# A change to a kernel

A Trainium2 kernel in raw Bass. Each change is traced through the code before it is run; then its result is given, and at the end why.

## The inputs

From the reference program:

~~~python
kernel_name = 'mk_lm_tower_d1_tok_ids512_r4_e1dd5a'
~~~

The reference program's inputs, by name, type and shape:

~~~text
x: int32 [16, 256]
L0_tok_pos_table: float32 [512, 128]
L0_tok_nest_table: float32 [16, 128]
L0_tok_seg_table: float32 [8, 128]
L0_tok_W: float32 [384, 128]
L0_attn_w_qkv: float32 [1536, 128]
L0_attn_w_out: float32 [128, 512]
L0_attn_b_out: float32 [128]
L0_attn_proj: float32 [64, 64]
L0_ffn_Wg: float32 [128, 8]
L0_ffn_bg: float32 [8]
L0_ffn_W1: float32 [8, 128, 512]
L0_ffn_b1: float32 [8, 512]
L0_ffn_W2: float32 [8, 512, 128]
L0_ffn_b2: float32 [8, 128]
~~~

## The kernel

This version passes the check below. Parts that the changes do not touch are left out, as marked.

~~~python
import struct
from contextlib import ExitStack
import concourse.bass as bass
from concourse import mybir
class Steps:
    def __init__(self, eng, sem):
        self.eng, self.sem, self.count = eng, sem, 0
    def done(self, instruction):
        self.add(instruction)
        self.wait()
    def add(self, instruction):
        instruction.then_inc(self.sem, 1)
# ... lines 13 to 16 left out
    def wait(self):
        self.eng.wait_ge(self.sem, self.count)
# ... lines 19 to 28 left out
def wait(eng, sem, count):
    if not isinstance(count, int) or count > 0:
        eng.wait_ge(sem, count)
def lm_tower_kernel(nc, x, pos_table, nest_table, seg_table, tok_w, w_qkv, w_out, b_out, proj,
# ... lines 33 to 41 left out
    B, S = x.shape
# ... lines 43 to 45 left out
    TILES = B * S // P
# ... lines 47 to 54 left out
    TOP = 2
# ... lines 56 to 60 left out
    CHOICES = TOP * B * S
# ... lines 62 to 71 left out
    HALF = SEQS // 2
# ... lines 73 to 82 left out
    assert TOP * EARLY_SEQS * S // P - E + 1 >= EARLY
    SUMMED = 2 * EARLY_SEQS
    SUMMED_BY = TOP * EARLY_SEQS * S // P + E
# ... lines 86 to 89 left out
    def live(n, count=SEQS):
        return not isinstance(n, int) or 0 <= n < count
# ... lines 92 to 135 left out
    with ctx:
# ... lines 137 to 143 left out
        before = sb("before", [P, P], bf16)
# ... lines 145 to 147 left out
        token_at = sb("token_at", [P, TILES - SUMMED, P])
# ... lines 149 to 161 left out
        token_id = sb("token_id", [P, TILES])
# ... lines 163 to 221 left out
        h = sb("h", [P, TILES, DX])
# ... lines 223 to 230 left out
        chosen = sb("chosen", [P, 2, TOP, E])
        chosen_at = sb("chosen_at", [P, 2, TOP, E])
# ... lines 233 to 235 left out
        row_id = sb("row_id", [P, 3, 2, TOP], i32)
# ... lines 237 to 273 left out
        Y_LAST = (TILES - SUMMED) // Y_TILES
        Y_SUMS = SUMMED // Y_TILES
        SUM_FROM, SUM_EVERY, SUM_EARLY = SUMMED_BY + 5, 2, 3
        y_sum = sb("y_sum", [P, TOP, SUMMED, D])
        y_last = y_sum[:, :, 0:TILES - SUMMED, :]
# ... lines 279 to 358 left out
        s_slots = [sem(f"rows_in_slots{a}") for a in range(2)]
# ... lines 360 to 394 left out
        y_at = [y_dram[k * B * S:(k + 1) * B * S, :].rearrange("(p t) d -> p t d", p=P) for k in range(TOP)]
# ... lines 396 to 398 left out
        def read_sum(eng, n):
# ... lines 400 to 405 left out
            for k in range(TOP):
# ... lines 407 to 410 left out
        def zero_last(eng):
            for k in range(TOP):
                eng.dma_start(y_at[k][:, SUMMED:TILES, :], y_last[:, 0, :, :]).then_inc(s_y_zero, 16)
# ... lines 414 to 430 left out
        def _(sp):
# ... lines 432 to 469 left out
            for a in range(2):
                sp.wait_ge(s_slots[a], 16 * 2 * TOP * EARLY_SEQS // 2)
# ... lines 472 to 493 left out
            for a in range(2):
                sp.wait_ge(s_late[a], 16 * 2 * TOP * (SEQS - EARLY_SEQS) // 2)
# ... lines 496 to 503 left out
        def _(pool):
# ... lines 505 to 548 left out
            nc.gpsimd.iota(token_id[:, :], [[1, TILES]], base=0, channel_multiplier=TILES,
                           allow_small_or_imprecise_dtypes=True)
            nc.gpsimd.iota(token_at[:, :, :], [[1, TILES - SUMMED], [TILES, P]], base=SUMMED, channel_multiplier=0,
# ... lines 552 to 606 left out
            def scatter(p, a, first=0, last=2 * TOP, changed=None):
# ... lines 608 to 615 left out
                for j, k in [(n // TOP, n % TOP) for n in range(first, last)]:
                    nc.gpsimd.indirect_dma_start(
                        slots_dram[:, :], bass.IndirectOffsetOnAxis(row_id[:, place_of(p, a), j, k:k + 1], 0),
                        rows[:, place_of(p, a), j, :], None)\
                        .then_inc(s_late[a] if p >= EARLY_SEQS else s_slots[a], 16)
            def sequence(p, a, half):
# ... lines 622 to 634 left out
            def place_y(n, a, i, experts):
                if not live(n, PLACED):
                    return
                if isinstance(n, int) and n == EARLY - 1:
                    pool.wait_ge(s_y_zero, 16 * TOP)
# ... lines 640 to 652 left out
            for n in range(2 * TOP):
# ... lines 654 to 657 left out
            for n in range(2 * TOP):
# ... lines 659 to 663 left out
        def _(act):
# ... lines 665 to 669 left out
            act.dma_start(out_rows[:, :], w_out[:, :]).then_inc(s_att_w, 16)
            act.dma_start(gate_w[:, :], w_gate[:, :]).then_inc(s_gate_w, 16)
            act.dma_start(gate_b[:, :], b_gate.rearrange("(o d) -> o d", o=1).to_broadcast([P, E])).then_inc(s_gate_w, 16)
            act.dma_start(bias_col[:, :], b_out.rearrange("(d o) -> d o", o=1)).then_inc(s_gate_w, 16)
            def table_mid(n):
                act.wait_ge(s_tab_one, n + 1)
                nc.scalar.activation(qkv_table[0:2 * SLOT, n, :], rest_one[:, n, :], ACT.Copy).then_inc(s_tab_mid, 1)
            def table_low(n):
                act.wait_ge(s_tab_two, n + 1)
                nc.scalar.activation(qkv_table[0:SLOT, n, :], rest_two[:, n, :], ACT.Copy).then_inc(s_tab_out, 1)
            act.wait_ge(s_t1, 1)
            nc.scalar.activation(rows_T[:, :], ps_q[:, 0:2 * P + 2 * TR], ACT.Copy).then_inc(s_t1c, 1)
            act.wait_ge(s_t1, 2)
            nc.scalar.activation(proj_T[:, :], ps_k[:, 0:P], ACT.Copy).then_inc(s_t1c, 1)
            act.wait_ge(s_zT, 1)
            nc.scalar.activation(zT[:, :], ps_ln[:, 0:TR + 2 * P], ACT.Copy).then_inc(s_zTc, 1)
            act.wait_ge(s_gate_p, 1)
            nc.scalar.activation(gate_c[:, :], ps_k[:, 0:E], ACT.Copy).then_inc(s_gate_c, 1)
            act.wait_ge(s_wT, 1)
            nc.scalar.activation(w_in[:, 0, :], ps_out[:, 0, :], ACT.Copy, scale=DH ** -0.5).then_inc(s_w_in, 1)
            act.wait_ge(s_wT, 2)
            nc.scalar.activation(w_in[:, 1, :], ps_out[:, 1, :], ACT.Copy).then_inc(s_w_in, 1)
            act.wait_ge(s_tab, 1)
            nc.scalar.activation(qkv_table[:, 0, :], ps_oy[0:TR, :], ACT.Copy).then_inc(s_tab_hi, 1)
            act.wait_ge(s_wT, 3)
            nc.scalar.activation(w_in[:, 2, :], ps_v[:, :], ACT.Copy).then_inc(s_w_in, 1)
            act.wait_ge(s_tab, 2)
            nc.scalar.activation(qkv_table[:, 1, :], ps_qT[0:TR, :], ACT.Copy).then_inc(s_tab_hi, 1)
            table_mid(0)
            table_mid(1)
            table_low(0)
            table_low(1)
            act.wait_ge(s_tab, 3)
            nc.scalar.activation(qkv_table[:, 2, :], ps_out[0:TR, 0, :], ACT.Copy).then_inc(s_tab_hi, 1)
            table_mid(2)
            act.wait_ge(s_out_T, 1)
            nc.scalar.activation(out_w[:, :, 0:D], ps_qT[:, :], ACT.Copy).then_inc(s_out_w, 1)
            nc.scalar.activation(out_w[:, :, D:DX], ps_oy[:, 0:HC * E].rearrange("p (c e) -> p c e", c=HC), ACT.Copy)\
                .then_inc(s_out_w, 1)
            def k_exp(t, b, a):
                act.wait_ge(s_ks, t + 1)
                nc.scalar.activation(k_prime[:, a, :], k_prime[:, a, :], ACT.Exp, scale=rstd[:, b, a:a + 1])\
                    .then_inc(s_kp, 1)
            def v_copy(t, p, b, a):
                act.wait_ge(s_v, t + 1)
                wait(act, s_c, t - 1)
                act.wait_ge(s_norm, p + 1)
                nc.scalar.activation(v_ones[:, a, :, 0:DH], ps_v[:, :].rearrange("p (h d) -> p h d", h=HEADS),
                                     ACT.Copy, scale=rstd[:, b, a:a + 1]).then_inc(s_vo, 1)
            def qT_exp(t, a):
                act.wait_ge(s_qT, t + 1)
                wait(act, s_o, t - 1)
                nc.scalar.activation(qT[:, a, :, :], ps_qT[:, :], ACT.Exp).then_inc(s_qTr, 1)
            def context_copy(t, a):
                act.wait_ge(s_c, t + 1)
                nc.scalar.activation(context[0:DH, a, :, 0, :], ps_ctx[0:DH], ACT.Copy)
                nc.scalar.activation(context[DH:P, a, :, 1, :], ps_ctx[DH:P], ACT.Copy).then_inc(s_cr, 1)
            def oT_copy(t, a):
                act.wait_ge(s_oT, t + 1)
                nc.scalar.activation(oT[:, a, :, :], ps_oy[:, :], ACT.Copy).then_inc(s_oTr, 1)
            def y_copy(t):
                act.wait_ge(s_y, t + 1)
                nc.scalar.activation(h[:, t, :], ps_oy[:, 0:DX], ACT.Copy).then_inc(s_h2, 1)
            def normalize_second(p, a):
                act.wait_ge(s_shift, p + 1)
                for k in range(2):
                    last = nc.scalar.activation(rows[:, place_of(p, a), k, 0:D], h[:, 2 * p + k, 0:D], ACT.Identity, bias=shift2[:, 1 - a, k:k + 1],
                                                scale=rstd[:, 1 - a, 2 + k:3 + k])
                last.then_inc(s_xhat2, 1)
            def exps_of(p, a):
                act.wait_ge(s_below, p + 1)
                at = place_of(p, a)
                for k in range(2):
                    nc.scalar.activation(rows[:, at, k, D:D + E], below[:, k, :], ACT.Exp,
                                         accum_out=rows[:, at, k, WEIGHT_AT:WEIGHT_AT + 1])
                nc.scalar.activation(rows[:, at, :, SECOND_AT], below_second[:, :], ACT.Exp).then_inc(s_exps, 1)
            def row_places(p, a):
                act.wait_ge(s_mask, p + 1)
                for k in range(2):
                    last = nc.scalar.activation(rows[:, place_of(p, a), k, PLACE_AT:ROW], chosen[:, k, 1, :], ACT.Identity,
# ... lines 750 to 787 stand in the diff
            row_places(SEQS - 3, 1)
            act.wait_ge(s_b1, 1)
            nc.scalar.activation(b1_T[:, :], ps_b1, ACT.Copy).then_inc(s_b1r, 1)
            act.wait_ge(s_b1r, 1)
            def slot_tile(n, a, i, experts):
                if live(n + 1, FTILES):
                    act.wait_ge(s_sT, n + 2)
                    nc.scalar.activation(sT[:, (a + 1) % 2, :], ps_slot[:, 0:P], ACT.Copy).then_inc(s_sTr, 1)
                if live(n, FTILES):
                    act.wait_ge(s_up[0], n + 1)
                    wait(act, s_down, n - 1)
                    for c in BLOCKS[0]:
                        last = nc.scalar.activation(hT[:, a % 2, c, :], ps_up[a % 2][0][:, c * P:c * P + P], ACT.Relu,
                                                    bias=b1_T[:, bass.ds(experts[0] * FC + c, 1)])
                    last.then_inc(s_hid[0], 1)
                if live(n - 2, FTILES):
                    b = (a - 2) % RING
                    act.wait_ge(s_yb, n - 1)
                    if live(n - 2 - RING, FTILES):
                        act.wait_ge(s_placed[b], 16 * (i if b == a - 2 else i - 1))
                    nc.scalar.activation(y[:, b, :], y_biased[:, b % 2, :], ACT.Copy,
                                         scale=slot_w[:, b, :]).then_inc(s_yr, 1)
            act.wait_ge(s_groups, 1)
            early = EarlyTiles(act, slot_tile, group_experts, s_groups)
            early.load()
            oT_copy(TILES - 1, 1)
            early.until(1)
            y_copy(TILES - 1)
            early.until(2)
            act.wait_ge(s_late[0], 16 * 2 * TOP)
            normalize_second(SEQS - 2, 0)
            early.until(7)
            exps_of(SEQS - 2, 0)
            row_places(SEQS - 2, 0)
            early.until(8)
            normalize_second(SEQS - 1, 1)
            early.until(14)
            exps_of(SEQS - 1, 1)
            row_places(SEQS - 1, 1)
            early.rest()
            slot_tiles(act, slot_tile, groups=group_experts)
            read_last(act, 1)
            write_last(act, 0)
        @block.vector
        def _(dve):
            step = Steps(dve, s_vec)
            nc.vector.memset(idle[:, :], 0.0).then_inc(s_idle, 1)
            step.done(nc.vector.memset(zeros[:, :], 0.0))
            dve.wait_ge(s_tok, 16)
            step.done(nc.vector.tensor_scalar(other[:, :], tokens[:, :], 39990, None, ALU.is_gt))
            step.done(nc.vector.tensor_tensor_scan(seg_count[:, :], other[:, :], zeros[:, :], 0.0, ALU.add, ALU.add))
            step.done(nc.vector.tensor_scalar(seg_int[:, :], seg_count[:, :], NSEG - 1, None, ALU.bitwise_and))
            nc.vector.tensor_scalar(segments[:, :], seg_int[:, :], float(NNEST), None, ALU.add).then_inc(s_ids, 1)
            step.done(nc.vector.tensor_scalar(fall[:, :], tokens[:, :], 40, None, ALU.is_equal))
            for code, op in ((123, ALU.add), (91, ALU.add), (41, ALU.subtract), (125, ALU.add), (93, ALU.add)):
                step.done(nc.vector.scalar_tensor_tensor(fall[:, :], tokens[:, :], code, fall[:, :], ALU.is_equal, op))
            dve.wait_ge(s_tok_w, 16)
            step.done(nc.vector.tensor_reduce(tok_sum[:, :], tok_rows[:, :, :], AX.X, ALU.add))
            step.done(nc.vector.tensor_scalar(tok_mean[:, :], tok_sum[:, :], 1.0 / D, None, ALU.mult))
            nc.vector.tensor_tensor(tok_c[:, :, :], tok_rows[:, :, :], tok_mean[:, :, None].to_broadcast([P, 3, D]),
                                    ALU.subtract).then_inc(s_tok_c, 1)
            step.done(nc.vector.tensor_tensor_scan(depth[:, :], fall[:, :], zeros[:, :], 0.0, ALU.add, ALU.add))
            step.done(nc.vector.tensor_tensor_scan(ceiling[:, :], depth[:, :], zeros[:, :], 0.0, ALU.max, ALU.max))
            step.done(nc.vector.tensor_tensor(depth[:, :], ceiling[:, :], depth[:, :], ALU.subtract))
            nc.vector.tensor_scalar(nesting[:, :], depth[:, :], float(NNEST - 1), 0.0, ALU.min, ALU.max)\
                .then_inc(s_ids, 1)
            def split_table(parts, whole, one, two):
                step.done(nc.vector.tensor_copy(parts, whole))
                step.done(nc.vector.tensor_tensor(one, whole[0:2 * SLOT], parts[0:2 * SLOT], ALU.subtract))
                step.done(nc.vector.tensor_copy(parts[0:2 * SLOT], one))
                step.done(nc.vector.tensor_tensor(two, one[0:SLOT], parts[0:SLOT], ALU.subtract))
                return nc.vector.tensor_copy(parts[0:SLOT], two)
            def rest_of_qkv(n, whole):
                dve.wait_ge(s_tab_hi, n + 1)
                nc.vector.tensor_tensor(rest_one[:, n, :], whole[0:2 * SLOT], qkv_table[0:2 * SLOT, n, :], ALU.subtract)\
                    .then_inc(s_tab_one, 1)
            def last_rest_of_qkv(n):
                dve.wait_ge(s_tab_mid, n + 1)
                nc.vector.tensor_tensor(rest_two[:, n, :], rest_one[0:SLOT, n, :], qkv_table[0:SLOT, n, :], ALU.subtract)\
                    .then_inc(s_tab_two, 1)
# ... lines 868 to 894 left out
            def embed(p, a):
                dve.wait_ge(s_emb, p + 1)
                half = 0 if p < HALF else 1
                nc.vector.tensor_tensor(h[:, 2 * p:2 * p + 2, :], ps_ln[:, 0:2 * DX].rearrange("p (a d) -> p a d", a=2),
                                        pos_part[:, half:half + 1, :].to_broadcast([P, 2, DX]), ALU.add).then_inc(s_h, 1)
# ... lines 900 to 942 left out
            def choose(p):
                wait(dve, s_row_at, p)
                return step.add(nc.vector.tensor_tensor(
                    chosen[:, :, :, :], expert_id[:, None, None, :].to_broadcast([P, 2, TOP, E]),
                    top_id[:, :, 0:TOP, None].to_broadcast([P, 2, TOP, E]), ALU.is_equal))
# ... lines 948 to 957 left out
            def rows_of_choices():
                return step.add(nc.vector.tensor_tensor(chosen_at[:, :, :, :], chosen[:, :, :, :],
                                                 row_at[:, :, None, :].to_broadcast([P, 2, TOP, E]), ALU.mult))
            def give_rows(p, a):
                nc.vector.tensor_reduce(row_id[:, place_of(p, a), :, :], chosen_at[:, :, :, :], AX.X, ALU.max).then_inc(s_id, 1)
            def even(p, a):
                t = 2 * p
                more, q_more, choice = live(t + 1, TILES), live(t + 2, TILES), live(p - 3)
# ... lines 966 to 1003 left out
            def odd(p, a):
                t = 2 * p + 1
                more, q_more = live(t + 1, TILES), live(t + 2, TILES)
# ... lines 1007 to 1168 left out
            def sequence(p, a, half):
# ... lines 1170 to 1192 left out
            def slot_tile(n, a, i, experts):
# ... lines 1194 to 1222 left out
                if isinstance(n, int) and n >= SUM_FROM and (n - SUM_FROM) % SUM_EVERY == 0:
                    add = (n - SUM_FROM) // SUM_EVERY
                    if add < TOP * SUM_EARLY:
                        add_y(add // TOP, add % TOP)
# ... lines 1227 to 1233 left out
            def add_y(c, k):
                if k == 0:
                    dve.wait_ge(s_read[c], 16 * TOP)
# ... lines 1237 to 1245 left out
            dve.wait_ge(s_h2, TILES)
# ... lines 1247 to 1290 left out
            for k in range(TOP):
# ... lines 1292 to 1298 left out
            for c in range(Y_LAST):
                at = slice(c * Y_TILES, c * Y_TILES + Y_TILES)
                dve.wait_ge(s_back[c], 16 * TOP)
# ... lines 1302 to 1307 left out
        def _(pe):
# ... lines 1309 to 1375 left out
                if live(p - 5):
                    pe.wait_ge(s_rankr, p - 4)
                else:
                    wait(pe, s_h, p)
                for j in range(2):
                    last = nc.tensor.matmul(ps_ln[:, j * DX:j * DX + DX], one_hot[:, a, P + j * P:2 * P + j * P],
                                            table[:, :], start=True, stop=True)
                last.then_inc(s_emb, 1)
            def product(n, ps, t, a, j, out_sem):
                if t == B:
                    position_product(n, 1, ps[:, :], False)
                last = t % B == B - 1
                nc.tensor.matmul(ps[:, :], change[:, a, j * P:j * P + P], qkv_table[:, n, :], start=False, stop=last, skip_group_check=True)\
                    .then_inc(out_sem, 1)
            def q_product(t, p, a, j):
                pe.wait_ge(s_change, p + 1)
                wait(pe, s_qs, t)
                if t == 0:
                    pe.wait_ge(s_tab_out, 1)
                product(0, ps_q, t, a, j, s_q)
            def k_product(t, a, j):
                wait(pe, s_ks, t)
                if t == 0:
                    pe.wait_ge(s_tab_out, 2)
                product(1, ps_k, t, a, j, s_k)
            def v_product(t, a, j):
                wait(pe, s_vo, t)
                if t == 0:
                    pe.wait_ge(s_tab_out, 3)
                product(2, ps_v, t, a, j, s_v)
            def q_transpose(t, a):
                pe.wait_ge(s_qs, t + 1)
                if t == 0:
                    pe.wait_ge(s_out_w, 2)
                wait(pe, s_cr, t)
                for c in range(HC):
                    last = nc.tensor.transpose(ps_qT[:, c * P:c * P + P], q_prime[:, a, c * P:c * P + P], idn)
                last.then_inc(s_qT, 1)
            def context_product(t, a):
                pe.wait_ge(s_kp, t + 1)
                pe.wait_ge(s_vo, t + 1)
                pe.wait_ge(s_qTr, t + 1)
                for n in range(HEADS):
                    r = DH * (n % 2)
                    last = nc.tensor.matmul(ps_ctx[r:r + DH, n // 2, :], k_prime[:, a, n * DH:n * DH + DH],
                                            v_ones[:, a, n, :], start=True, stop=True)
                last.then_inc(s_c, 1)
            def out_product(t, a):
                wait(pe, s_or, t)
                for r in range(2):
                    nc.tensor.matmul(heads[:, r, :, DH], part_ones[:, :], eps_parts[:, :], start=True, stop=False,
                                     skip_group_check=True)
                pe.wait_ge(s_cr, t + 1)
                for c in range(HC):
                    at = c % 2 * 2 * (DH + 1)
                    last = nc.tensor.matmul(ps_out[:, c // 2, at:at + 2 * (DH + 1)], qT[:, a, c, :],
                                            context[:, a, c, :, :].rearrange("p r d -> p (r d)"), start=False,
                                            stop=(c % 2 == 1), skip_group_check=True)
                last.then_inc(s_o, 1)
            def o_transpose(t, a):
                pe.wait_ge(s_or, t + 1)
                wait(pe, s_h2, t)
                for c in range(HC):
                    last = nc.tensor.transpose(ps_oy[:, c * P:c * P + P], heads_out[:, a, c * P:c * P + P], idn)
                last.then_inc(s_oT, 1)
            def y_product(t, a):
                pe.wait_ge(s_oTr, t + 1)
                nc.tensor.matmul(ps_oy[:, 0:DX], idn, h[:, t, :], start=True, stop=False)
                nc.tensor.matmul(ps_oy[:, 0:D], part_ones[:, :], bias_table[:, :], start=False, stop=False)
                for c in range(HC):
                    last = nc.tensor.matmul(ps_oy[:, 0:DX], oT[:, a, c, :], out_w[:, c, :], start=False, stop=(c == HC - 1))
                last.then_inc(s_y, 1)
            def rank_product(p):
                pe.wait_ge(s_mask, p + 1)
                nc.tensor.matmul(ps_ln[:, 0:E], before[:, :], mask[:, 0, :], start=True, stop=True)
                nc.tensor.matmul(ps_ln[:, E:2 * E], before[:, :], mask[:, 1, :], start=True, stop=False)
                nc.tensor.matmul(ps_ln[:, E:2 * E], ones[:, :], mask[:, 0, :], start=False, stop=True)
                nc.tensor.matmul(ps_ln[:, 2 * E:3 * E], ones[:, :], mask[:, 0, :], start=True, stop=False)
                nc.tensor.matmul(ps_ln[:, 2 * E:3 * E], ones[:, :], mask[:, 1, :], start=False, stop=True)\
                    .then_inc(s_rank, 1)
# ... lines 1456 to 1462 stand in the diff
                        q_product(t + 2, p + 1, 1 - a, j)
                    if j == 1 and live(p + 2):
# ... lines 1465 to 1479 stand in the diff
            sequences(sequence)
            def slot_tile(n, a, i, experts):
                if live(n + 1, FTILES):
                    b = (a + 1) % RING
                    pe.wait_ge(s_slot[b], 16 * (i + 1 if b == a + 1 else i + 2))
                    wait(pe, s_sTr, n + 1)
                    nc.tensor.transpose(ps_slot[:, 0:P], slot_rows[:, b, 0:D], idn).then_inc(s_sT, 1)
                if live(n, FTILES):
                    pe.wait_ge(s_sTr, n + 1)
                    pe.wait_ge(s_w1, n + 1)
                    for half in range(2):
                        wait(pe, s_hid[half], n - 1)
                        for c in BLOCKS[half]:
                            at = (c - BLOCKS[half][0]) * P
                            last = nc.tensor.matmul(ps_up[a % 2][half][:, at:at + P], w1_tile[:, a % 3, c * P:c * P + P],
                                                    sT[:, a % 2, :], start=True, stop=True)
                        last.then_inc(s_up[half], 1)
                if live(n - 1, FTILES):
                    b = (a - 1) % 2
                    for half in range(2):
                        pe.wait_ge(s_hid[half], n)
                    pe.wait_ge(s_w2, n)
                    wait(pe, s_yb, n - 2)
                    for c in range(FC):
                        last = nc.tensor.matmul(ps_y[b][:, 0:D], hT[:, b, c, :], w2_tile[:, (a - 1) % 3, c * D:c * D + D],
                                                start=(c == 0), stop=(c == FC - 1))
                    last.then_inc(s_down, 1)
            def join(i):
                n = PLACED + i
                pe.wait_ge(s_spread, i + 1)
                pe.wait_ge(s_yr, n + 1)
                for t in range(TILES - SUMMED):
                    last = nc.tensor.matmul(ps_joined[t // Y_TILES][:, t % Y_TILES * D:t % Y_TILES * D + D], spread[i][:, t, :],
                                            y[:, n % RING, :], start=(i == 0 and t % Y_TILES == 0),
                                            stop=(i == JOINED - 1 and t % Y_TILES == Y_TILES - 1), skip_group_check=True)
                    if i == JOINED - 1 and t % Y_TILES == Y_TILES - 1:
                        last.then_inc(s_joined, 1)
            pe.wait_ge(s_b1_w, 16)
            nc.tensor.transpose(ps_b1, b1_rows[:, :], ident[0:E * FC, 0:E * FC]).then_inc(s_b1, 1)
            early = EarlyTiles(pe, slot_tile)
            early.load()
            o_transpose(TILES - 1, 1)
            early.until(0)
            pe.wait_ge(s_b1r, 1)
            early.until(1)
            y_product(TILES - 1, 1)
            rank_product(SEQS - 3)
            pe.wait_ge(s_h2, TILES)
            early.until(8)
            rank_product(SEQS - 2)
            early.until(15)
            rank_product(SEQS - 1)
            early.rest()
            slot_tiles(pe, slot_tile)
            for i in range(JOINED):
                join(i)
_INS = ['x', 'L0_tok_pos_table', 'L0_tok_nest_table', 'L0_tok_seg_table', 'L0_tok_W', 'L0_attn_w_qkv',
        'L0_attn_w_out', 'L0_attn_b_out', 'L0_attn_proj', 'L0_ffn_Wg', 'L0_ffn_bg', 'L0_ffn_W1', 'L0_ffn_b1',
        'L0_ffn_W2', 'L0_ffn_b2']
_OUT = (16, 256, 128)
def kernel(**inputs):
    import numpy as _np
    import concourse.bacc as _bacc
    from concourse import mybir as _mybir
    from concourse.bass_utils import run_bass_kernel_spmd as _run
    nc = _bacc.Bacc("TRN2", target_bir_lowering=False, num_devices=1)
    arrays, args = {}, []
    for name in _INS:
        a = _np.ascontiguousarray(inputs[name])
        arrays[f"in_{name}"] = a
        args.append(nc.dram_tensor(f"in_{name}", a.shape, _mybir.dt.from_np(a.dtype), kind="ExternalInput").ap())
    args.append(nc.dram_tensor("out", _OUT, _mybir.dt.float32, kind="ExternalOutput").ap())
    lm_tower_kernel(nc, *args)
    r = _run(nc, [arrays], core_ids=[0])
    return r.results[0]["out"]
~~~

## The check

Each version is built for the chip and then run in the instruction-level simulator with its race detector on. The run must end, and the outputs must be finite and agree with the reference within bounds. A version can fail by a data race, a semaphore race, a deadlock, NaN or inf, wrong values, a read of memory that it has not written, or a refusal by the build. The simulator fills memory that was never written with NaN and refuses most reads of bytes that still belong to an earlier tile.

## Change 1, to the kernel above

~~~diff
--- before.py
+++ after.py
@@ -750,38 +750,29 @@
                                                 bias=token_id[:, 2 * p + k:2 * p + k + 1], scale=float(B * S))
                 last.then_inc(s_row_at, 1)
             def sequence(p, a, half):
-                t = 2 * p
-                if live(p):
-                    context_copy(t, 0)
-                if live(t + 1, TILES):
-                    v_copy(t + 1, p, a, 1)
-                if live(p - 3):
-                    exps_of(p - 3, 1 - a)
-                if live(t - 1, TILES):
-                    oT_copy(t - 1, 1)
-                if live(t + 1, TILES):
-                    k_exp(t + 1, a, 1)
-                    qT_exp(t + 1, 1)
-                if live(p - 3):
-                    row_places(p - 3, 1 - a)
-                if live(t - 1, TILES):
-                    y_copy(t - 1)
-                if live(p - 2):
-                    wait(act, s_slots[a], 16 * 2 * TOP * (half - 1))
-                    normalize_second(p - 2, a)
-                if live(p):
-                    context_copy(t + 1, 1)
-                if p == -1:
-                    table_low(2)
-                if live(t + 2, TILES):
-                    v_copy(t + 2, p + 1, 1 - a, 0)
-                if live(t, TILES):
-                    oT_copy(t, 0)
-                if live(t + 2, TILES):
-                    k_exp(t + 2, 1 - a, 0)
-                    qT_exp(t + 2, 0)
-                if live(t, TILES):
-                    y_copy(t)
+                for j in range(2):
+                    t = 2 * p + j
+                    if live(p):
+                        context_copy(t, j)
+                    if j == 0 and live(p - 3):
+                        exps_of(p - 3, 1 - a)
+                    if p == -1 and j == 0:
+                        table_low(2)
+                    if live(t - 1, TILES):
+                        oT_copy(t - 1, 1 - j)
+                    if j == 1 and live(p - 2):
+                        wait(act, s_slots[a], 16 * 2 * TOP * (half - 1))
+                        normalize_second(p - 2, a)
+                    if live(t + 1, TILES):
+                        k_exp(t + 1, (p + j) % 2, 1 - j)
+                    if j == 0 and live(p - 3):
+                        row_places(p - 3, 1 - a)
+                    if live(t + 1, TILES):
+                        qT_exp(t + 1, 1 - j)
+                    if live(t + 2, TILES):
+                        v_copy(t + 2, p + 1, 1 - a, j)
+                    if live(t - 1, TILES):
+                        y_copy(t - 1)
             act.wait_ge(s_ones, 3)
             sequences(sequence)
             exps_of(SEQS - 3, 1)
@@ -1456,7 +1447,6 @@
             def sequence(p, a, half):
                 for j in range(2):
                     t = 2 * p + j
-                    na, nj = (a, 1) if j == 0 else (1 - a, 0)
                     if live(p):
                         context_product(t, j)
                     if live(t + 2, TILES):
@@ -1465,15 +1455,17 @@
                         embed(p + 2, a)
                     if live(t - 1, TILES):
                         o_transpose(t - 1, 1 - j)
-                    if live(t + 2, TILES):
-                        k_product(t + 2, 1 - a, j)
+                    if live(t + 2, TILES) and p >= 0:
+                        v_product(t + 2, 1 - a, j)
                     if j == 0 and live(p - 3):
                         rank_product(p - 3)
                     if live(p):
                         out_product(t, j)
+                    if live(t + 2, TILES):
+                        k_product(t + 2, 1 - a, j)
                     if live(t + 1, TILES):
                         q_transpose(t + 1, 1 - j)
-                    if live(t + 2, TILES):
+                    if p == -1:
                         v_product(t + 2, 1 - a, j)
                     if live(t - 1, TILES):
                         y_product(t - 1, 1 - j)
~~~

### Trace

1. The diff, hunk by hunk.
 - Scalar `sequence`: two unrolled halves become `for j in range(2)`. `v_copy` moves from tile t+1 to tile t+2, placed after `qT_exp`. `normalize_second(p-2)` moves after `context_copy(2p+1)` and `oT_copy(2p)`. `row_places` moves before `qT_exp`. Touched: `v_ones`, `rstd`, `rows`, `h`, `ps_v`; `s_vo`, `s_kp`, `s_xhat2`, `s_row_at`, `s_h2`.
 - Tensor `sequence`, first hunk: the unused `na, nj` goes.
 - Tensor `sequence`, second hunk: `v_product(t+2)` goes before `rank_product` for p >= 0, `k_product(t+2)` goes after `out_product`, and v keeps its late place at p = -1. Touched: `ps_k`, `ps_v`, `change`; `s_k`, `s_v`.

2. Do the new indices name the same things? B=16, S=256 and P=128 give TILES=32, SEQS=16. `k_exp(t + 1, (p + j) % 2, 1 - j)`, taking `a` as the parity of p (the driver is left out): p=-1, j=1 gives tile 0, b=0, column 0, where the old call had b=1-a=0. p=4, j=0 gives tile 9, b=0, column 1, as before. p=15, j=0 gives tile 31, b=1. `v_copy(t + 2, p + 1, 1 - a, j)`: p=-1 gives tiles 0 and 1 with b=0, and p=14 gives tiles 30 and 31. Each tile from 0 to 31 is copied once. `embed` compares `p < HALF` in Python, so p is a plain integer here.

3. Do other calls keep their counts? `oT_copy(t-1)` and `y_copy(t-1)` cover tiles 0 to 30, and tile 31 stays in the tail. The old code issued `y_copy(2p-1)` and `y_copy(2p)` in the same two halves. `exps_of` and `row_places` keep p-3 once each. No increment is lost.

4. Start-up, p=-1. PE j=0: q(0), k(0), then v(0), waiting `s_tab_out` 1, 2, 3. Scalar j=0: `table_low(2)`, first as before, supplies the third; then `v_copy(0)` waits `s_v`>=1 and `s_norm`>=1. PE j=1: q(1), embed(1), k(1) with `s_ks`>=1, `q_transpose(0)`, then v(1) with `s_vo`>=1. Scalar j=1: `k_exp(0)`, `qT_exp(0)`, then `v_copy(1)` waits `s_v`>=2. Each wait between these two queues is met by an earlier item on the other queue.

5. p=0, j=0. PE `context_product(0)` needs `s_kp`, `s_vo`, `s_qTr` at 1, all supplied. v(2) waits `s_vo`>=2, from `v_copy(1)`, whose `wait(act, s_c, t - 1)` has count 0. `out_product(0)` waits `s_cr`>=1, then k(2), then `q_transpose(1)`. Scalar: `context_copy(0)`, `k_exp(1)`, `qT_exp(1)`, then `v_copy(2)` on `s_v`>=3, `s_c`>=1, `s_norm`>=2. The printed waits between the two queues form no cycle.

6. Middle trip p=6, j=0 (t=12). Does PE v(14) overwrite `ps_v` while tile 13 is read? `wait(pe, s_vo, t)` is `s_vo`>=14, reached after `v_copy(13)`. Does `v_copy(14)` overwrite `v_ones[:, 0]` under `context_product(12)`? It waits `s_c`>=13, which is exactly tile 12. Both reuses are guarded by count.

7. Can `v_copy(2p+2)` stall on `s_norm`>=p+2, now that it stands before `y_copy(2p-1)` and `context_copy(2p+1)`? The lines computing the norm are left out. The old scalar queue ran `normalize_second(p-2)`, reading `rstd[:, 1 - a, 2 + k]`, before `context_copy(2p+1)`. PE `q_product(2p+3)` waits `s_qs`>=2p+3 ahead of `out_product(2p+1)`. `qT_exp` has no scale, so the vector side apparently scales q with this norm, ahead of that product. A dependence on `y_copy(2p-1)` is unlikely: the second norm paired with it concerns p-2, whose last tile is 2p-3. No cycle is visible, though this rests partly on unseen lines.

8. Does `row_places(p-3)` before `qT_exp(2p+1)` close a cycle through `s_mask`? PE's `rank_product(p-3)` already waits `s_mask`>=p-2 ahead of `q_transpose(2p+1)`, in both versions. The mask therefore never depended on that `qT_exp`.

9. `normalize_second(p-2)` now follows `oT_copy(2p)`, which needs `s_or`>=2p+1. Could the vector engine hold that back for `s_xhat2`? The consumers of `s_xhat2` are not printed; the p-2 result is not an attention operand. The operation still precedes `k_exp(2p+2)`, so a wait on `s_kp` for reusing `rstd` still covers it, the ScalarE queue being strict FIFO. `v_copy` of a sequence's second tile now comes before `k_exp` of that tile, also covered.

10. `oT_copy(t-1)` has no own wait for `y_product(t-3)`, which read that slot of `oT`. It waits `s_oT`>=t, and `o_transpose(t-1)` follows `y_product(t-2)` on PE. The Trainium skill's TensorE page says matmuls start and complete in program order, so that reader is finished. `context_copy(t)` is safe likewise through `s_c`.

11. k(t+2) is later. `wait(pe, s_ks, t)` still demands `s_ks`>=t+2. `out_product(t)` waits `s_or`>=t, which `o_transpose(t-1)` already demanded, and `s_cr`>=t+1, from `context_copy(t)`. `q_transpose(t+1)` still follows k. `k_exp(t+1)` needs tile t+1, whose product was issued a half earlier.

12. Who releases `change[:, a]`? Both k and v read it. Formerly v(2p+3) was the last reader of the pair and now k(2p+3) is. If the writer of the buffer waits only on `s_v`, k's read would be unordered. The writer and its waits are left out. A wait on `s_c`, or a vector writer that has already consumed `s_k`, would cover both. This stays open and no printed line makes it fail.

13. Legality: no operand shape or engine changes. `ps_ln` keeps its order of embed and rank. The accumulating k and v products keep their own order within `ps_k` and `ps_v`, with the same `stop` tiles, so the values are unchanged.

14. Weighing: printed waits are count-based, move with their calls and close every reuse of `ps_v`, `v_ones`, `ps_k`, `oT`. The riskiest new access among the printed ones is the early `v_copy(t+2)`, closed by `wait(act, s_c, t - 1)` and `act.wait_ge(s_norm, p + 1)`. The residual risks are the unseen release of `change` (a data race) and then a cycle through `s_norm`. The forecast is a pass.

Verdict before the run: it passes the check (chance of passing: 70 in 100).

### Result

The version passed the check. It also gave the right result on a Trainium2 chip.

## Why change 1 passed

A near version deadlocked:

~~~text
DeadlockException: Deadlock detected!
simulate(): machine quiescent with 15 timeline(s) still parked — deadlock:
  Core 0: PE waits for ACT, ACT waits for PE.
  The program has branches, so an instruction said to be still to come may never run.
  Core 0: PE is stuck at I-9446 (Matmult, kernel.py:1379): qkv_tables_split (Sem129) is 2 and must be >= 3. ACT I-2317 (Activation, kernel.py:679) would add 1, but comes 2 instructions after I-2314, where ACT is stuck.
  Core 0: ACT is stuck at I-2314 (EventSemaphore, just before kernel.py:717): v_done (Sem148) is 0 and must be 
~~~

From that version to this one:

~~~diff
--- before.py
+++ after.py
@@ -757,5 +757,5 @@
                     if j == 0 and live(p - 3):
                         exps_of(p - 3, 1 - a)
-                    if p == -1 and j == 1:
+                    if p == -1 and j == 0:
                         table_low(2)
                     if live(t - 1, TILES):
@@ -1456,5 +1456,5 @@
                     if live(t - 1, TILES):
                         o_transpose(t - 1, 1 - j)
-                    if live(t + 2, TILES):
+                    if live(t + 2, TILES) and p >= 0:
                         v_product(t + 2, 1 - a, j)
                     if j == 0 and live(p - 3):
@@ -1466,4 +1466,6 @@
                     if live(t + 1, TILES):
                         q_transpose(t + 1, 1 - j)
+                    if p == -1:
+                        v_product(t + 2, 1 - a, j)
                     if live(t - 1, TILES):
                         y_product(t - 1, 1 - j)
~~~

The change moves `v_copy` to tile t+2, so the pass p = -1, j = 0 now issues `v_copy(0)`, which waits `s_v` >= 1. On the tensor queue `v_product(0)` first waits `pe.wait_ge(s_tab_out, 3)`, and the third increment comes only from `table_low(2)` on the scalar queue. The line `if p == -1 and j == 0:` puts `table_low(2)` ahead of `v_copy(0)`, so it can supply the third increment before ScalarE blocks.

The near version had `j == 1` there. Its message shows the cycle: PE stuck with `qkv_tables_split` at 2 where 3 is needed, ACT stuck with `v_done` at 0, and the activation that would add 1 still behind ACT's wait. By the code these are `s_tab_out`, `s_v` and `table_low(2)`.

The rule comes from the code and the message: an in-order queue must issue the producer of an increment before it waits on something that needs it. The unchanged kernel kept this by placing `if p == -1: table_low(2)` before its `v_copy(t + 2, ...)`.

The late `v_product` at p = -1 does not break this cycle by itself, since `v_product(0)` would still wait for 3. Whether it is needed was not run. In later passes `v_copy` is held by `s_c` >= t-1 and `s_norm` >= p+1, and `v_product` by `s_vo` >= t.

The trace in hindsight. The forecast was right. Step 4 decided it: it placed `table_low(2)` before `v_copy(0)` and named it as the source of the third increment. Its counts, and those of steps 5 and 6, recompute. One remark is false: step 9 says `v_copy` of a second tile "now comes before `k_exp` of that tile"; the old code already issued `v_copy(t + 1, ...)` before `k_exp(t + 1, ...)`. Step 14 named the steady-state `v_copy` as riskiest, where the near run points to the first pass. Steps 7, 9 and 12 rested on left-out lines. The pass shows no deadlock through `s_norm` or `s_xhat2`, and no race reported by the simulator on `change`; it does not show which line orders the release of `change`.

To carry over. When a software-pipelined stage is issued one tile earlier, replay the prologue pass: each one-time producer must stand on its in-order queue before the first wait whose other side needs that producer's increment.
